# A change to a kernel

A Trainium2 kernel in Tile for eight cores. Each change is traced through the code before it is run; then its result is given, and at the end why.

## The inputs

From the reference program:

~~~python
kernel_name = 'mk_adj_preln_d1_adj_r2_1c4a02'
_drawn_inputs = setup_float32
def setup_float32(seed: int=0):
    np.random.seed(seed)
    _w = jnp.asarray
    def _rec_inputs():
        import jax
        import jax.numpy as jnp
        _gk = jax.random.key(0)
        x = 7.22e-05 + 1 * jax.random.normal(jax.random.fold_in(_gk, 1), (16, 512, 512), jnp.float32)
        _a = jax.random.bernoulli(jax.random.fold_in(_gk, 2), 0.03125, (16, 512, 512))
        _a = jnp.logical_or(_a, jnp.swapaxes(_a, -1, -2))
        _a = jnp.logical_or(_a, jnp.eye(512, dtype=bool))
        _af = _a.astype(jnp.float32)
        _af = _af * jax.random.uniform(jax.random.fold_in(_gk, 3), (16, 512, 512), jnp.float32, 0.05, 4.42607)
        adj = _af
        return (x, adj)
    x, adj = _rec_inputs()
    def _L0_gnn_setup():
        import jax, jax.numpy as jnp
        import numpy as np
        NUM_HEADS = 16
        key = jax.random.key(0)
        ks = jax.random.split(key, 7)
        B, N, D = (16, 256, 512)
        return {'x': jax.random.normal(ks[0], (B, N, D), dtype=jnp.float32), 'spatial_encoding': jax.random.normal(ks[1], (B, N, N), dtype=jnp.float32), 'edge_encoding': jax.random.normal(ks[2], (B, N, N), dtype=jnp.float32), 'Wq': jax.random.normal(ks[3], (D, D), dtype=jnp.float32) * D ** (-0.5), 'Wk': jax.random.normal(ks[4], (D, D), dtype=jnp.float32) * D ** (-0.5), 'Wv': jax.random.normal(ks[5], (D, D), dtype=jnp.float32) * D ** (-0.5), 'Wo': jax.random.normal(ks[6], (D, D), dtype=jnp.float32) * D ** (-0.5)}
    _L0_gnn_all = _L0_gnn_setup()
    _L0_gnn_in = {k: v for k, v in _L0_gnn_all.items() if k in ('Wq', 'Wk', 'Wv', 'Wo')}
    del _L0_gnn_all
    return {'x': x, 'adj': adj, 'L0_gnn_Wq': _L0_gnn_in['Wq'], 'L0_gnn_Wk': _L0_gnn_in['Wk'], 'L0_gnn_Wv': _L0_gnn_in['Wv'], 'L0_gnn_Wo': _L0_gnn_in['Wo']}
def setup_float32(seed=0):
    import zlib
    import numpy as np
    out = dict(_drawn_inputs(seed))
    spreads = {}
    factors = {'L0_gnn_Wq': 3.249, 'L0_gnn_Wk': 3.203}
    for name, (base, spread) in spreads.items():
        noise = np.random.default_rng([zlib.crc32(name.encode()), seed]).standard_normal(out[name].shape)
        drawn = base * np.exp(spread * noise) if base else spread * noise
        out[name] = jnp.asarray(drawn.astype(out[name].dtype))
    for name, factor in factors.items():
        out[name] = (out[name] * factor).astype(out[name].dtype)
    return out
def setup_inputs():
    return {k: jnp.asarray(v).astype(jnp.bfloat16) for k, v in setup_float32(0).items()}
~~~

## The kernel

This version passes the check below.

~~~python
import concourse.bass as bass
import concourse.mybir as mybir
import concourse.tile as tile
from concourse.libnrt import (
    PhysicalAddress,
    get_dma_mask_from_physical,
    logical_to_physical_core_id,
)
BF = mybir.dt.bfloat16
F32 = mybir.dt.float32
AF = mybir.ActivationFunctionType
ALU = mybir.AluOpType
ENG = mybir.EngineType
GUARD_ENGINES = [ENG.PE, ENG.Activation, ENG.DVE, ENG.Pool, ENG.SP]
WARM = 36
NB = 2
N = 512
D = 512
T = 4
G = 4
HPG = 4
HD = 32
SCALE = float(D) ** -0.5
EPS = 1e-5
NORM2 = 768.0
SUM_LO, SUM_HI = 2.4787522e-3, 2.3538527e17
SCHEDULE = [
    "D st 0 0", "D st 0 1", "D ag 0 0", "D ag 0 1", "D ve 0 0", "D st 0 2", "P wt q 0", "A wtE q 0",
    "D st 0 3", "D ag 0 2", "D ag 0 3", "P wt k 1", "D ve 0 1", "P wt k 3", "A wtE k 1", "D la 0 0",
    "P wt k 2", "D la 0 1", "A wtE k 3", "P ht 0 0", "D wtE k 2", "P wt q 1", "A htE 0 0",
    "D la 0 2", "P ht 0 1", "D la 0 3", "P wt q 3", "A wtE q 1", "D htE 0 1", "P ht 0 2",
    "A wtE q 3", "P ht 0 3", "D htE 0 2", "P at 0 2", "D htE 0 3", "P at 0 3", "A atE 0 2",
    "P at 0 1", "P q 0 1", "A atE 0 3", "A atE 0 1", "P k 0 1", "A qE 0 1", "P at 1 1", "D kE 0 1",
    "P at 1 2", "A atE 1 1", "P k 0 3", "A atE 1 2", "D st 1 0", "P wt o 2", "D kE 0 3", "P wt k 0",
    "A wtE o 2", "P q 0 0", "D wtE k 0", "D st 1 1", "P wt v 0", "D ag 1 0", "A qE 0 0", "D ag 1 1",
    "P wt v 1", "D ve 1 0", "P wt v 2", "A wtE v 0", "D wtE v 1", "P k 0 0", "D wtE v 2",
    "D st 1 2", "P wt o 0", "D st 1 3", "A kE 0 0", "P at 0 0", "P k 0 2", "D wtE o 0", "A atE 0 0",
    "D ag 1 2", "D ag 1 3", "A sq 0 0", "D sq 0 1", "P S 0", "P S 1", "D kE 0 2", "A exp 0",
    "P wt v 3", "P nm 0 0", "D ve 1 1", "D wtE v 3", "P wt o 1", "P wt o 3", "D nmE 0 0", "A exp 1",
    "D la 1 0", "P S 2", "D wtE o 3", "P v 0 2", "D la 1 1", "A exp 2", "D bias 0", "P S 3",
    "A wtE o 1", "P ht 1 1", "D vE 0 2", "P S 4", "A exp 3", "P v 0 3", "D htE 1 1", "D la 1 2",
    "A exp 4", "D bias 1", "P S 5", "P v 0 0", "A exp 5", "D vE 0 3", "P S 6", "D vE 0 0", "P S 7",
    "A exp 6", "P v 0 1", "D bias 2", "A exp 7", "P S 8", "D vE 0 1", "P wt q 2", "P ht 1 0",
    "A exp 8", "D wtE q 2", "P S 9", "D bias 3", "P q 0 3", "A exp 9", "P S 10", "D la 1 3",
    "A htE 1 0", "P pv 0 0 0 4 2 2", "D qE 0 3", "A exp 10", "D bias 4", "P S 11", "P ht 1 2",
    "A exp 11", "P pv 0 0 0 4 0 2", "D pvE 0 0 0 4 2 2", "P S 12", "D htE 1 2", "P S 13",
    "D pvE 0 0 0 4 0 2", "A exp 12", "P q 0 2", "D bias 5", "A exp 13", "P S 14", "P ht 1 3",
    "P v 1 2", "A exp 14", "D htE 1 3", "D bias 6", "A qE 0 2", "P S 15", "P q 1 0", "A exp 15",
    "D vE 1 2", "D sq 0 2", "P S 16", "P S 17", "D qE 1 0", "A exp 16", "P q 1 3", "D bias 7",
    "A exp 17", "P S 18", "P k 1 0", "D qE 1 3", "A exp 18", "D bias 8", "P S 19",
    "P pv 0 1 0 4 0 2", "A exp 19", "D kE 1 0", "P S 20", "D pvE 0 1 0 4 0 2", "P pv 0 1 0 4 2 2",
    "A exp 20", "D bias 9", "P S 21", "P k 1 2", "A exp 21", "D pvE 0 1 0 4 2 2", "P S 22",
    "D kE 1 2", "P S 23", "A exp 22", "P q 1 1", "D bias 10", "A exp 23", "P S 24", "P nm 0 1",
    "P v 1 0", "A exp 24", "D nmE 0 1", "D bias 11", "A qE 1 1", "P S 25", "P S 26", "D vE 1 0",
    "A exp 25", "P pv 0 2 0 4 2 2", "D sq 0 3", "A exp 26", "P at 1 0", "D pvE 0 2 0 4 2 2",
    "P S 27", "P nm 0 3", "P v 1 1", "A exp 27", "D nmE 0 3", "D bias 12", "A atE 1 0", "P S 28",
    "P S 29", "D vE 1 1", "A exp 28", "P nm 0 2", "P k 1 3", "D bias 13", "A exp 29", "P S 30",
    "D nmE 0 2", "D kE 1 3", "P at 1 3", "A exp 30", "P rw 0", "D bias 14", "P S 31", "P q 1 2",
    "A atE 1 3", "A exp 31", "D rwE 0", "D sq 1 0", "P S 32", "P rw 1", "D qE 1 2", "A exp 32",
    "P S 33", "D rwE 1", "P nm 1 0", "D bias 15", "P k 1 1", "A exp 33", "D nmE 1 0", "P S 34",
    "A kE 1 1", "D bias 16", "P S 35", "P pv 0 3 0 4 0 2", "A sq 1 1", "P pv 0 2 0 4 0 2",
    "D pvE 0 3 0 4 0 2", "A sq 1 2", "P nm 1 1", "D pvE 0 2 0 4 0 2", "A exp 34", "P v 1 3",
    "D nmE 1 1", "D sq 1 3", "A exp 35", "P S 36", "D vE 1 3", "P nm 1 2", "P nm 1 3", "A exp 36",
    "P ot 0 2 0 4", "D nmE 1 2", "D nmE 1 3", "D bias 17", "P S 37", "P fl", "P ot 0 1 0 4",
    "A exp 37", "P S 38", "D flE", "P pv 0 3 0 4 2 2", "A exp 38", "D otE 0 2 0 4", "X load",
    "D pvE 0 3 0 4 2 2", "P S 39", "A otE 0 1 0 4", "P S 40", "D bias 18", "P pv 1 0 0 2 0 4",
    "A exp 39", "P ot 0 3 0 4", "A exp 40", "D pvE 1 0 0 2 0 4", "P S 41", "P ot 0 0 0 4",
    "D otE 0 3 0 4", "A exp 41", "P ot 1 0 0 2", "D otE 0 0 0 4", "P S 42", "D otE 1 0 0 2", "X G",
    "A exp 42", "D bias 19", "D bias 20", "P S 43", "P S 44", "A exp 43", "P op 0 1 0", "A exp 44",
    "D bias 21", "P S 45", "P op 0 0 0", "A exp 45", "D opE 0 1 0", "P S 46", "D opE 0 0 0",
    "X ex 0", "P S 47", "A exp 46", "P op 0 2 0", "D bias 22", "A exp 47", "P S 48", "D opE 0 2 0",
    "P op 0 3 0", "A exp 48", "D bias 23", "P S 49", "P pv 1 2 0 2 0 4", "A exp 49", "D opE 0 3 0",
    "X ex 1", "P S 50", "D pvE 1 2 0 2 0 4", "P pv 1 3 0 2 0 4", "A exp 50", "D bias 24", "P S 51",
    "P ot 1 2 0 2", "A exp 51", "P S 52", "P pv 1 1 0 2 0 4", "D pvE 1 3 0 2 0 4", "A exp 52",
    "D otE 1 2 0 2", "P S 53", "D pvE 1 1 0 2 0 4", "P pv 1 0 2 1 0 4", "A exp 53", "P ot 1 3 0 2",
    "D pvE 1 0 2 1 0 4", "P S 54", "P ot 1 1 0 2", "D otE 1 3 0 2", "A exp 54", "P ot 1 0 2 1",
    "D otE 1 1 0 2", "P S 55", "D bias 25", "P op 1 1 0", "A exp 55", "D otE 1 0 2 1", "D bias 26",
    "P S 56", "P op 1 0 1", "A exp 56", "D opE 1 1 0", "D bias 27", "P S 57", "A opE 1 0 1",
    "X ex 2", "P S 58", "P pv 1 2 2 1 0 4", "A exp 57", "P pv 1 1 2 1 0 4", "D pvE 1 2 2 1 0 4",
    "P pv 1 3 2 1 0 4", "A exp 58", "D pvE 1 1 2 1 0 4", "P S 59", "D pvE 1 3 2 1 0 4",
    "P ot 1 2 2 1", "P ot 1 1 2 1", "A exp 59", "P S 60", "D otE 1 2 2 1", "D otE 1 1 2 1",
    "P ot 1 3 2 1", "D bias 28", "A exp 60", "P S 61", "D bias 29", "A exp 61", "P pv 1 0 3 1 0 4",
    "P S 62", "A otE 1 3 2 1", "D pvE 1 0 3 1 0 4", "P S 63", "A exp 62", "P pv 1 1 3 1 0 4",
    "D bias 30", "P op 1 2 1", "A exp 63", "D pvE 1 1 3 1 0 4", "D bias 31", "P pv 1 2 3 1 0 4",
    "A opE 1 2 1", "X ex 3", "P ot 1 0 3 1", "P ot 1 1 3 1", "A otE 1 0 3 1", "A otE 1 1 3 1",
    "D pvE 1 2 3 1 0 4", "P pv 1 3 3 1 0 4", "P ot 1 2 3 1", "D pvE 1 3 3 1 0 4", "D otE 1 2 3 1",
    "P ot 1 3 3 1", "D otE 1 3 3 1", "P op 1 3 0", "D opE 1 3 0", "X ex 4",
]
LOADS = "wq0 wk wq a0 x1a a1 wk0 wo wv x1b".split()
def input_shard_spec():
    ax = ("core_a", "core_b", "hbm")
    return {"x": (ax, None, None), "adj": (ax, None, None)}
def kernel(tc, ins, outs):
    nc = tc.nc
    out = outs[0]
    x, adj = ins["x"], ins["adj"]
    wins = {k: ins["L0_gnn_W" + k] for k in "qkvo"}
    with (
        tc.sbuf_pool(name="const", bufs=1) as cp,
        tc.sbuf_pool(name="work", bufs=2) as wp,
        tc.psum_pool(name="ps", bufs=3) as ps,
    ):
        idle = cp.tile([128, 128], BF, name="idle")
        nc.vector.memset(idle[:], 0.0)
        ident = cp.tile([128, 128], BF, name="ident")
        nc.gpsimd.memset(ident[:], 1.0)
        nc.gpsimd.affine_select(
            out=ident[:], in_=ident[:], compare_op=ALU.is_equal, fill=0.0,
            base=0, pattern=[[-1, 128]], channel_multiplier=1,
        )
        epsn = cp.tile([128, 1], F32, name="epsn")
        nc.gpsimd.memset(epsn[:], -0.5)
        chunks = [(0, 0, 2), (0, 2, 2), (1, 0, 2), (1, 2, 1), (1, 3, 1)]
        last_groups = [(1,), (2, 3), (4, 5), (6, 7)]
        recv = [cp.tile([128, 7, L * D], BF, name=f"recv{i}") for i, (_, _, L) in enumerate(chunks)]
        xs = [cp.tile([128, T, D], BF, name=f"xs{b}") for b in range(NB)]
        an = [cp.tile([128, T, N], BF, name=f"an{b}") for b in range(NB)]
        wn = {k: cp.tile([128, 4, D], BF, name=f"wn_{k}", tag="wn", bufs=4) for k in "qkvo"}
        wt = {k: cp.tile([128, 4, D], BF, name=f"wt_{k}") for k in "qkvo"}
        def load_x(b, ts, eng):
            eng.dma_start(
                out=xs[b][:, ts, :], in_=x[b].rearrange("(p t) d -> p t d", t=T)[:, ts, :]
            )
        def load_w(k, cs, eng):
            eng.dma_start(
                out=wn[k][:, cs, :], in_=wins[k].rearrange("(c p) d -> p c d", p=128)[:, cs, :]
            )
        def load_adj(b, eng):
            eng.dma_start(out=an[b][:], in_=adj[b].rearrange("(p t) m -> p t m", t=T))
        load_x(0, slice(0, 1), nc.sync)
        load_x(0, slice(1, 2), nc.scalar)
        load_x(0, slice(2, 3), nc.sync)
        load_x(0, slice(3, 4), nc.scalar)
        loads = {
            "x1a": lambda: load_x(1, slice(0, 2), nc.sync),
            "x1b": lambda: load_x(1, slice(2, 4), nc.sync),
            "a0": lambda: load_adj(0, nc.sync),
            "a1": lambda: load_adj(1, nc.sync),
            "wq0": lambda: load_w("q", slice(0, 1), nc.sync),
            "wk0": lambda: load_w("k", slice(0, 1), nc.sync),
            "wq": lambda: load_w("q", slice(1, 4), nc.sync),
            "wk": lambda: load_w("k", slice(1, 4), nc.sync),
            "wv": lambda: load_w("v", slice(0, 4), nc.sync),
            "wo": lambda: load_w("o", slice(0, 4), nc.sync),
        }
        for name in LOADS:
            loads[name]()
        va = [cp.tile([128, T, 16, HD + 1], BF, name=f"va{b}") for b in range(NB)]
        for b in range(NB):
            nc.gpsimd.memset(va[b][:, :, :, HD:HD + 1], 1.0)
        hT = [cp.tile([128, 4, N], BF, name=f"hT{b}") for b in range(NB)]
        ET = [cp.tile([128, T, N], BF, name=f"ET{b}") for b in range(NB)]
        qk = [cp.tile([128, G, 2, N], BF, name=f"qk{b}") for b in range(NB)]
        osb = [cp.tile([128, T, D], BF, name=f"osb{b}") for b in range(NB)]
        oT = [cp.tile([128, G, N], BF, name=f"oT{b}") for b in range(NB)]
        ok = cp.tile([128, NB, G * 32 + 3 * T], BF, name="ok")
        one = cp.tile([128, 1], BF, name="one")
        nc.gpsimd.memset(one[:], 1.0)
        two = cp.tile([128, 128], BF, name="two")
        nc.gpsimd.tensor_scalar(two[:], ident[:], 2.0, None, ALU.mult)
        hsel = cp.tile([128, 2, HPG], BF, name="hsel")
        nc.gpsimd.memset(hsel[:], 0.0)
        hmask = cp.tile([128, HPG], BF, name="hmask")
        nc.gpsimd.memset(hmask[:], 0.0)
        for h4 in range(HPG):
            r = slice(h4 * HD, (h4 + 1) * HD)
            nc.gpsimd.memset(hmask[r, h4:h4 + 1], 1.0)
            nc.gpsimd.memset(hsel[r, 0, h4:h4 + 1], 1.0 / (NORM2 * SCALE * SCALE))
            nc.gpsimd.memset(hsel[r, 1, h4:h4 + 1], 1.0 / NORM2)
        def m_tile(dt=F32):
            return ps.tile([128, 2048 // mybir.dt.size(dt)], dt, name="m", tag="m", bufs=4)
        held = {}
        def transpose_n(srcs):
            pt = m_tile(BF)
            for i, s in enumerate(srcs):
                nc.tensor.transpose(pt[:, i * 128:(i + 1) * 128], s, ident[:])
            n = len(srcs)
            return pt[:, :n * 128].rearrange("p (a b) -> p a b", a=n)
        def evac(eng, dst, src, scale=None):
            if eng == "A":
                if scale is None:
                    nc.scalar.copy(dst, src)
                else:
                    nc.scalar.mul(dst, src, scale)
            elif scale is None:
                nc.vector.tensor_copy(dst, src)
            else:
                nc.vector.tensor_scalar(dst, src, scale, None, ALU.mult)
        def wt_pe(k, eb):
            return transpose_n([wn[k][:, eb, dk * 128:(dk + 1) * 128] for dk in range(4)])
        def wt_ev(eng, pt, k, eb):
            evac(eng, wt[k][:, :, eb * 128:(eb + 1) * 128], pt)
        xh, st, mv, ve, rs = {}, {}, {}, {}, {}
        def ln_stats(b, t):
            if t == 0:
                xh[b] = wp.tile([128, T, D], BF, name="xh", tag="xh", bufs=1)
                st[b] = wp.tile([128, T, 6], F32, name="st")
                mv[b] = wp.tile([128, T, 2], F32, name="mv")
                ve[b] = wp.tile([128, T], F32, name="ve")
                rs[b] = wp.tile([128, T], F32, name="rs")
            nc.vector.bn_stats(st[b][:, t, :], xs[b][:, t, :])
        def ln_aggr(b, t):
            nc.vector.bn_aggr(mv[b][:, t, :], st[b][:, t, :])
        def ln_scale(b, half):
            h = slice(2 * half, 2 * half + 2)
            nc.vector.tensor_scalar(ve[b][:, h], mv[b][:, h, 1], EPS, None, ALU.add)
            nc.gpsimd.tensor_tensor(rs[b][:, h], ve[b][:, h], epsn[:].to_broadcast([128, 2]), ALU.pow)
        def ln_apply(b, t):
            nc.vector.tensor_scalar(
                xh[b][:, t, :], xs[b][:, t, :], mv[b][:, t, 0:1], rs[b][:, t:t + 1],
                ALU.subtract, ALU.mult,
            )
        def ht_pe(b, t):
            return transpose_n([xh[b][:, t, dk * 128:(dk + 1) * 128] for dk in range(4)])
        def ht_ev(eng, pt, b, t):
            dst = hT[b][:, :, t * 128:(t + 1) * 128]
            if eng == "A":
                nc.scalar.activation(dst, pt, AF.Relu)
            else:
                nc.vector.tensor_scalar(dst, pt, 0.0, None, ALU.max)
        def at_pe(b, t):
            cols = an[b][:].rearrange("p t (q u) -> p t u q", u=T)
            return transpose_n([cols[:, tt, t, :] for tt in range(T)])
        def at_ev(eng, pt, b, t):
            nc.scalar.activation(
                ET[b][:, t, :].rearrange("p (a c) -> p a c", a=4), pt, AF.Exp, scale=2.0
            )
        def proj(k, b, g):
            pm = m_tile()
            for dk in range(4):
                nc.tensor.matmul(
                    pm[:], lhsT=wt[k][:, dk, g * 128:(g + 1) * 128], rhs=hT[b][:, dk, :],
                    start=dk == 0, stop=dk == 3,
                )
            return pm
        def q_ev(eng, pm, b, g):
            evac(eng, qk[b][:, g, 0, :], pm[:], SCALE)
        def k_ev(eng, pm, b, g):
            evac(eng, qk[b][:, g, 1, :], pm[:])
        def v_pe(b, t):
            pm = m_tile()
            for dk in range(4):
                nc.tensor.matmul(
                    pm[:], lhsT=hT[b][:, dk, t * 128:(t + 1) * 128], rhs=wt["v"][:, dk, :],
                    start=dk == 0, stop=dk == 3,
                )
            return pm
        def v_ev(eng, pm, b, t):
            evac(eng, va[b][:, t, :, :HD], pm[:].rearrange("p (h d) -> p h d", d=HD))
        NV = 32
        RING = 9
        ring = cp.tile([128, 4 * RING, 512], BF, name="ring")
        visits = [(0, g, 0, 4, u) for g in range(G) for u in range(4)]
        visits += [(1, g, t0, L, u) for t0, L in ((0, 2), (2, 1), (3, 1)) for g in range(G)
                   for u in range(L)]
        slot = {}
        for i, v in enumerate(visits):
            slot[v] = (i % RING) * 4
        def scores(k):
            S = ps.tile([128, 2, 512], F32, name="S", tag="S", bufs=2)
            units = (2 * k, 2 * k + 1)
            for i in range(4):
                for n, un in enumerate(units):
                    b, g, t0, L, u = visits[un // 4]
                    h4, W = un % 4, 128 * L
                    per = 512 // W
                    if i >= per:
                        continue
                    mt = u * per + i
                    r = slice(h4 * HD, (h4 + 1) * HD)
                    nc.tensor.matmul(
                        S[:, n, i * W:(i + 1) * W],
                        lhsT=qk[b][r, g, 1, mt * 128:(mt + 1) * 128],
                        rhs=qk[b][r, g, 0, t0 * 128:t0 * 128 + W],
                        start=True, stop=True, tile_position=(h4 * HD, 0),
                    )
            return S
        def expo(S, k):
            s0 = (2 * k) % (4 * RING)
            nc.scalar.activation(ring[:, s0:s0 + 2, :], S[:], AF.Exp)
        def bias(i):
            b, g, t0, L, u = visits[i]
            W = 128 * L
            per = 512 // W
            s0 = slot[b, g, t0, L, u]
            P = ring[:, s0:s0 + 4, :].rearrange("p h (i w) -> p h i w", w=W)
            e = ET[b][:, u * per:(u + 1) * per, t0 * 128:t0 * 128 + W]
            nc.vector.tensor_tensor(
                P, P, e.unsqueeze(1).to_broadcast([128, HPG, per, W]), ALU.mult
            )
        def pv_pe(b, g, t0, L, h0, nh):
            per = 4 // L
            om = m_tile()
            ov = om[:, :L * nh * (HD + 1)].rearrange("p (l j c) -> p l j c", l=L, j=nh)
            for l in range(L):
                for j in range(nh):
                    for mt in range(T):
                        s0 = slot[b, g, t0, L, mt // per] + h0 + j
                        w0 = (mt % per) * 128 * L + l * 128
                        nc.tensor.matmul(
                            ov[:, l, j, :],
                            lhsT=ring[:, s0, w0:w0 + 128],
                            rhs=va[b][:, mt, g * HPG + h0 + j, :],
                            start=mt == 0, stop=mt == T - 1,
                        )
            return ov
        def pv_ev(eng, ov, b, g, t0, L, h0, nh):
            rec = wp.tile([128, L, nh, 1], F32, name="rec", tag="rec", bufs=4)
            c0 = (g * HPG + h0) * HD
            nc.vector.reciprocal(rec[:], ov[:, :, :, HD:HD + 1])
            nc.vector.tensor_tensor(
                osb[b][:, t0:t0 + L, c0:c0 + nh * HD].rearrange("p l (j c) -> p l j c", j=nh),
                ov[:, :, :, :HD], rec[:].to_broadcast([128, L, nh, HD]), ALU.mult,
            )
        def ot_pe(b, g, t0, L):
            return transpose_n([osb[b][:, t0 + l, g * 128:(g + 1) * 128] for l in range(L)])
        def ot_ev(eng, pt, b, g, t0, L):
            evac(eng, oT[b][:, g, t0 * 128:(t0 + L) * 128].rearrange("p (a c) -> p a c", a=L), pt)
        def op_pe(b, t, add):
            pm = m_tile()
            for g in range(G):
                nc.tensor.matmul(
                    pm[:], lhsT=oT[b][:, g, t * 128:(t + 1) * 128], rhs=wt["o"][:, g, :],
                    start=g == 0, stop=g == G - 1 and not add,
                )
            if add:
                nc.tensor.matmul(pm[:], lhsT=ident[:], rhs=xs[b][:, t, :], start=False, stop=True)
            return pm
        def op_ev(eng, pm, b, t, add):
            if add:
                evac(eng, osb[b][:, t, :], pm[:])
            else:
                nc.vector.tensor_tensor(osb[b][:, t, :], pm[:], xs[b][:, t, :], ALU.add)
        sq = {}
        def square(eng, b, g):
            sq[b, g] = wp.tile([128, 2, N], BF, name="sq", tag="sq", bufs=2)
            if eng == "A":
                nc.scalar.activation(sq[b, g][:], qk[b][:, g], AF.Square)
            else:
                nc.vector.tensor_tensor(sq[b, g][:], qk[b][:, g], qk[b][:, g], ALU.mult)
        def nm_pe(b, g):
            pm = m_tile()
            pv = pm[:, :32].rearrange("p (j t h) -> p j t h", j=2, t=T)
            for j in range(2):
                for t in range(T):
                    nc.tensor.matmul(
                        pv[:, j, t, :], lhsT=sq[b, g][:, j, t * 128:(t + 1) * 128],
                        rhs=hsel[:, j, :], start=True, stop=True,
                    )
            return pm
        def nm_ev(eng, pm, b, g):
            nc.vector.tensor_scalar(ok[:, b, g * 32:(g + 1) * 32], pm[:, :32], 1.0, None, ALU.is_le)
        def rw_pe(b):
            pm = m_tile()
            for t in range(T):
                for mt in range(T):
                    nc.tensor.matmul(
                        pm[:, t:t + 1], lhsT=ET[b][:, mt, t * 128:(t + 1) * 128], rhs=one[:],
                        start=mt == 0, stop=mt == T - 1,
                    )
            return pm
        def rw_ev(eng, pm, b):
            c = G * 32
            for i, (v, op) in enumerate(
                ((SUM_LO, ALU.is_ge), (SUM_HI, ALU.is_le), (float(N), ALU.not_equal))
            ):
                nc.vector.tensor_scalar(
                    ok[:, b, c + i * T:c + (i + 1) * T], pm[:, :T], v, None, op
                )
        flag = cp.tile([1, 1], mybir.dt.int32, name="flag")
        CHECKS = NB * (G * 32 + 3 * T)
        def fl_pe():
            pm = m_tile()
            nc.tensor.matmul(
                pm[0:1, :CHECKS], lhsT=one[:], rhs=ok[:].rearrange("p b c -> p (b c)"),
                start=True, stop=True,
            )
            return pm
        def fl_ev(eng, pm):
            low = wp.tile([1, 1], F32, name="low")
            nc.vector.tensor_reduce(
                out=low[:], in_=pm[0:1, :CHECKS], op=ALU.min, axis=mybir.AxisListType.X
            )
            nc.vector.tensor_scalar(flag[:], low[:], 127.5, None, ALU.is_lt)
        def safe_attention(b, room, more):
            ast, kst, pr = room[:, 0, :], room[:, 1, :], room[:, 2, :]
            pT = room[:, 3, :].rearrange("p (a c) -> p a c", a=T)
            of, qm = more[:, 0, :], more[:, 1, :128]
            vst = more[:, 1, 128:128 + T * (HD + 1)].rearrange("p (t c) -> p t c", t=T)
            hi = wp.tile([128, 4], F32, name="hi", tag="hi", bufs=1)
            with tc.For_i(0, T, 1) as nt:
                nc.vector.tensor_copy(
                    ast.rearrange("p (u q) -> p u q", u=T),
                    an[b][:, bass.ds(nt, 1), :].rearrange("p one (q u) -> p (one u) q", u=T),
                )
                with tc.For_i(0, G, 1) as g:
                    nc.scalar.copy(
                        kst, qk[b][:, bass.ds(g, 1), 1, :].rearrange("p one n -> p (one n)")
                    )
                    with tc.For_i(0, HPG, 1) as h4:
                        nc.vector.tensor_tensor(
                            qm,
                            qk[b][:, bass.ds(g, 1), 0, bass.ds(nt * 128, 128)].rearrange(
                                "p one n -> p (one n)"
                            ),
                            hmask[:, bass.ds(h4, 1)].to_broadcast([128, 128]), ALU.mult,
                        )
                        nc.scalar.copy(
                            vst, va[b][:, :, bass.ds(g * HPG + h4, 1), :].rearrange(
                                "p t one c -> p t (one c)"
                            ),
                        )
                        sm = m_tile()
                        nc.tensor.matmul(sm[:], lhsT=two[:], rhs=ast, start=True, stop=False)
                        nc.tensor.matmul(sm[:], lhsT=qm, rhs=kst, start=False, stop=True)
                        nc.vector.tensor_reduce(
                            out=hi[:, 0:1], in_=sm[:], op=ALU.max, axis=mybir.AxisListType.X
                        )
                        nc.vector.tensor_reduce(
                            out=hi[:, 1:2], in_=sm[:], op=ALU.min, axis=mybir.AxisListType.X
                        )
                        nc.vector.tensor_scalar(hi[:, 3:4], hi[:, 0:1], -1.0, None, ALU.mult)
                        nc.scalar.activation(pr, sm[:], AF.Exp, bias=hi[:, 3:4])
                        nc.vector.tensor_scalar(hi[:, 0:1], hi[:, 0:1], 0.0, None, ALU.not_equal)
                        nc.vector.tensor_scalar(hi[:, 1:2], hi[:, 1:2], 0.0, None, ALU.not_equal)
                        nc.vector.tensor_tensor(hi[:, 2:3], hi[:, 0:1], hi[:, 1:2], ALU.max)
                        pt = transpose_n([pr[:, mt * 128:(mt + 1) * 128] for mt in range(T)])
                        nc.vector.tensor_copy(pT, pt)
                        om = m_tile()
                        for mt in range(T):
                            nc.tensor.matmul(
                                om[:, :HD + 1], lhsT=pT[:, mt, :], rhs=vst[:, mt, :],
                                start=mt == 0, stop=mt == T - 1,
                            )
                        nc.vector.reciprocal(hi[:, 0:1], om[:, HD:HD + 1])
                        nc.vector.tensor_scalar(
                            of[:, bass.ds((g * HPG + h4) * HD, HD)], om[:, :HD],
                            hi[:, 0:1], hi[:, 2:3], ALU.mult, ALU.mult,
                        )
                pt = transpose_n([of[:, g * 128:(g + 1) * 128] for g in range(G)])
                nc.vector.tensor_copy(pT, pt)
                pm = m_tile()
                for g in range(G):
                    nc.tensor.matmul(
                        pm[:], lhsT=pT[:, g, :], rhs=wt["o"][:, g, :],
                        start=g == 0, stop=g == G - 1,
                    )
                row = xs[b][:, bass.ds(nt, 1), :].rearrange("p one d -> p (one d)")
                nc.vector.tensor_tensor(row, pm[:], row, ALU.add)
        bad = []
        def load_flag():
            bad.append(nc.values_load(flag[0:1, 0:1], engines=GUARD_ENGINES))
        def guard():
            with tc.If(bad[0] != 0):
                room = wp.tile([128, 4, D], BF, name="room", tag="xh", bufs=1)
                more = wp.tile([128, 2, N], BF, name="more", tag="sq", bufs=2)
                for b in range(NB):
                    safe_attention(b, room, more)
                    nc.vector.memset(oT[b][:], 0.0)
                b = NB - 1
                nc.vector.memset(osb[b][:], 0.0)
                nc.vector.memset(va[b][:, :, :, :HD], 0.0)
                nc.vector.memset(qk[b][:], 0.0)
                nc.vector.memset(ET[b][:], 1.0)
                nc.vector.memset(ring[:], 1.0)
                for key, S in held.items():
                    assert key[0] == "S", key
                    nc.vector.memset(S[:], 0.0)
        with tc.collective(
            replica_groups=[list(range(8))], shared_outs=[r[:] for r in recv],
            sems=len(chunks) - 1 + len(last_groups),
        ) as cc:
            def exchange(ci):
                b, t0, L = chunks[ci]
                mine = osb[b][:, t0:t0 + L, :].rearrange("p t d -> p (t d)")
                for arm in tc.SwitchCoreId([ENG.Pool, ENG.SP], n=128):
                    lead = arm.logical - arm.logical % 8
                    root = logical_to_physical_core_id(lead, arm.node_id_4)
                    groups = [tuple(range(1, 8))] if ci < len(chunks) - 1 else last_groups
                    if arm.logical == lead:
                        rows = out.rearrange("(r b) (p t) d -> r b p t d", b=NB, t=T)
                        nc.gpsimd.dma_start(
                            out=rows[0, b, :, t0:t0 + L, :], in_=osb[b][:, t0:t0 + L, :]
                        )
                        if ci == 0:
                            cc.wait_entry_barrier(synchronizes=[])
                        for i, ranks in enumerate(groups):
                            total = 0
                            for r in ranks:
                                other = logical_to_physical_core_id(lead + r, arm.node_id_4)
                                total += bin(get_dma_mask_from_physical(other, root)).count("1")
                            first, last = ranks[0] - 1, ranks[-1]
                            cc.wait_inc(cc.sems[ci + i], total, acquire=[recv[ci][:, first:last, :]])
                            for r in ranks:
                                nc.sync.dma_start(
                                    out=rows[r, b, :, t0:t0 + L, :],
                                    in_=recv[ci][:, r - 1, :].rearrange("p (t d) -> p t d", t=L),
                                )
                    else:
                        pa = PhysicalAddress.from_phys(root, node_id=arm.node_id_4)
                        rank = arm.logical - lead
                        i = [rank in ranks for ranks in groups].index(True)
                        cc.remote_dma(
                            recv[ci][:, rank - 1, :], mine,
                            remote_sem=cc.sems[ci + i], pid=pa.pnc, routing_id=pa.rid,
                            dma_engine_mask=get_dma_mask_from_physical(int(arm) % 128, root),
                        )
            starts = {
                "wt": wt_pe, "at": at_pe, "ht": ht_pe, "v": v_pe, "pv": pv_pe, "ot": ot_pe,
                "op": op_pe, "S": scores, "nm": nm_pe, "rw": rw_pe, "fl": fl_pe,
                "q": lambda b, g: proj("q", b, g), "k": lambda b, g: proj("k", b, g),
            }
            ends = {
                "wt": wt_ev, "at": at_ev, "ht": ht_ev, "v": v_ev, "pv": pv_ev, "ot": ot_ev,
                "op": op_ev, "q": q_ev, "k": k_ev, "nm": nm_ev, "rw": rw_ev, "fl": fl_ev,
            }
            others = {"st": ln_stats, "ag": ln_aggr, "ve": ln_scale, "la": ln_apply, "bias": bias, "ex": exchange, "G": guard, "load": load_flag}
            with tc.manual_schedule(engines={ENG.PE, ENG.DVE, ENG.Activation}):
                warm = m_tile()
                for _ in range(WARM):
                    nc.tensor.matmul(warm[:, :128], lhsT=idle[:], rhs=idle[:], start=True, stop=True)
                for step in SCHEDULE:
                    eng, name, *args = step.split()
                    args = tuple(int(a) if a.isdigit() else a for a in args)
                    if name == "exp":
                        expo(held.pop(("S",) + args), *args)
                    elif name in starts:
                        held[(name,) + args] = starts[name](*args)
                    elif name == "sq":
                        square(eng, *args)
                    elif name in others:
                        others[name](*args)
                    else:
                        ends[name[:-1]](eng, held.pop((name[:-1],) + args), *args)
~~~

## The check

Each version is built for the chip and then run in the instruction-level simulator with its race detector on. The run must end, and the outputs must be finite and agree with the reference within bounds. A version can fail by a data race, a semaphore race, a deadlock, NaN or inf, wrong values, a read of memory that it has not written, or a refusal by the build. The simulator fills memory that was never written with NaN and refuses most reads of bytes that still belong to an earlier tile. Tile gives a tile its slot at its first write; tiles of one tag take their slots in the order in which the code first writes them, while other ready work may be reordered; a deadlock over slots is found when the kernel is built.

## Change 1, to the kernel above

~~~diff
--- before.py
+++ after.py
@@ -86,7 +86,7 @@
     "D pvE 1 2 3 1 0 4", "P pv 1 3 3 1 0 4", "P ot 1 2 3 1", "D pvE 1 3 3 1 0 4", "D otE 1 2 3 1",
     "P ot 1 3 3 1", "D otE 1 3 3 1", "P op 1 3 0", "D opE 1 3 0", "X ex 4",
 ]
-LOADS = "wq0 wk wq a0 x1a a1 wk0 wo wv x1b".split()
+LOADS = "wq0 wk0 wq wk a0 wv x1a x1b a1 wo".split()
 def input_shard_spec():
     ax = ("core_a", "core_b", "hbm")
     return {"x": (ax, None, None), "adj": (ax, None, None)}
@@ -115,7 +115,7 @@
         recv = [cp.tile([128, 7, L * D], BF, name=f"recv{i}") for i, (_, _, L) in enumerate(chunks)]
         xs = [cp.tile([128, T, D], BF, name=f"xs{b}") for b in range(NB)]
         an = [cp.tile([128, T, N], BF, name=f"an{b}") for b in range(NB)]
-        wn = {k: cp.tile([128, 4, D], BF, name=f"wn_{k}", tag="wn", bufs=4) for k in "qkvo"}
+        wn = {k: cp.tile([128, 4, D], BF, name=f"wn_{k}", tag="wn", bufs=3) for k in "qkvo"}
         wt = {k: cp.tile([128, 4, D], BF, name=f"wt_{k}") for k in "qkvo"}
         def load_x(b, ts, eng):
             eng.dma_start(
@@ -288,6 +288,10 @@
             nc.vector.tensor_tensor(
                 P, P, e.unsqueeze(1).to_broadcast([128, HPG, per, W]), ALU.mult
             )
+            if i in (3, 9, 20):
+                t = wp.tile([128, 2048], BF, name="tt", tag="tt", bufs=1)
+                nc.gpsimd.tensor_tensor(t[:, :1024].rearrange("p (h w) -> p h w", h=2).rearrange("p h (i w) -> p h i w", w=W), P[:, 0:2], e.unsqueeze(1).to_broadcast([128, 2, per, W]), ALU.mult)
+                nc.gpsimd.tensor_tensor(t[:, 1024:], t[:, :1024], t[:, :1024], ALU.mult)
         def pv_pe(b, g, t0, L, h0, nh):
             per = 4 // L
             om = m_tile()
~~~

### Trace

1. The diff, hunk by hunk.
   - `LOADS` is reordered to `wq0 wk0 wq wk a0 wv x1a x1b a1 wo`. It touches the order of first writes to `xs`, `an` and the four `wn` tiles on the sync queue.
   - Tag `wn` in pool `const` goes from `bufs=4` to `bufs=3`. Four tiles, `wn_q`, `wn_k`, `wn_v` and `wn_o`, now share three slots of 4·512·2 = 4096 bytes per partition.
   - `bias(i)` gains, for i = 3, 9 and 20, a tile `tt` of 2048 BF (4096 bytes, one slot in `work`) and two GpSimd products. These read `P` (ring) and `e` (ET), then `t` itself.

2. Are all loads still issued? The old list has ten names: wq0, wk, wq, a0, x1a, a1, wk0, wo, wv, x1b. The new list has the same ten, each once. `wq0` plus `wq` cover chunks 0 and 1:4, `wk0` plus `wk` likewise, and `wv` and `wo` cover 0:4. No byte is left unwritten by the list itself. Closed.

3. Space: `wn` gives back 4096 bytes and `tt` takes 4096, so the sum per partition is unchanged from the passing version. Closed by 4·4096 = 3·4096 + 4096.

4. Slots of tag `wn`. First writes come in code order: `wq0` gives q slot 0, `wk0` gives k slot 1, and `wv` gives v slot 2. `wo` comes last and is the first write of `wn_o`, the fourth tile on three slots. It needs one of q, k or v to be released, and a release depends on all accessors of that tile. The readers are the transposes in `wt_pe`: `transpose_n([wn[k][:, eb, ...])`, one step per chunk `eb`. Each tile has four `P wt` steps.

5. Is any of the three tiles finished before `wn_o` is first read? The order of the `P wt` steps in `SCHEDULE` is:
   - q 0, k 1, k 3, k 2, q 1, q 3, **o 2**, k 0, v 0, v 1, v 2, o 0, v 3, o 1, o 3, q 2.
   - The text around the first `o` step is `"P k 0 3", "A atE 1 2", "D st 1 0", "P wt o 2", "D kE 0 3", "P wt k 0"`.
   - At `P wt o 2`, q has had 0, 1 and 3, with `P wt q 2` still to come (after `"A exp 8"`'s neighbours, far later). k has had 1, 2 and 3, with `P wt k 0` two entries later. v has had no reader at all; its last is `P wt v 3`.
   
   So none of the three is released by then.

6. Can PE step past `P wt o 2`? The steps run under `tc.manual_schedule(engines={ENG.PE, ENG.DVE, ENG.Activation})`, which names PE, so its instructions keep the written order. The Trainium skill states that matmuls start and complete in program order, and a transpose is such a matmul. The earliest possible release is k's, at `P wt k 0`, which stands behind `P wt o 2` on PE.
   
   The chain is: `P wt o 2` waits on the `wo` DMA; the `wo` DMA waits on a slot; the slot waits on `P wt k 0` (or `v 3`, or `q 2`); each of those waits for PE to pass `P wt o 2`. This is a cycle. Choosing another victim does not help, since all three last readers lie behind it.

7. Does the reordered `LOADS` avoid or worsen this? `wo` is last on the sync list, so the other nine loads are issued ahead of it, and PE does reach `P wt o 2`. Putting another weight last would change which tile waits, but as written the order leaves `o` fourth, and the cycle stays.

8. The GpSimd lines. For i = 3, `visits[3]` is (0,0,0,4,3): W = 512, per = 1. The view of `t[:, :1024]` is [128,2,1,512], matching `P[:, 0:2]` and the broadcast `e`. For i = 9, the visit is (0,2,0,4,1), with the same shapes. For i = 20, the entry is the fifth of batch 1, (1,2,0,2,0): W = 256, per = 2, shape [128,2,2,256]. All operands are SBUF and bf16, so GpSimd's lack of a PSUM port does not matter.

9. Ordering of these lines: `P` was just written by the DVE product, and Tile's access history orders the Pool read after it and the next `expo` write into that ring slot after the read. The second product reads `t[:, :1024]`, written by the first in full, and writes the disjoint upper half. `tt` reuse with one slot waits only on earlier Pool work, which depends on nothing later. Nothing reads `t` afterwards, so values are unaffected. Closed.

10. Weighing: the GpSimd additions and the load list close. The `wn` slot cycle is certain on every schedule that keeps PE's written order, and Tile's slot allocation meets it before any simulation. The forecast is a deadlock over slots, found at build.

Verdict before the run: it deadlocks (chance of passing: 3 in 100).

### Result

The version deadlocked.

~~~text
concourse.bass_interp.DeadlockException: Deadlock detected!
Tile wn_o_122 (needed by I-140, InstDMACopy from kernel.py::125) is waiting for a slot of tag 'wn' of pool 'const' (bufs=3); all of that tag's slots are held by wn_k_120, wn_q_119, wn_v_121.
If the tiles on a line above must be live at the same time, raise bufs= for their tag or give some of them another tag.
Core 0, ins I-355, InstMatmult from kernel.py::176 deadlocked waiting for instruction I-140, InstDMACopy from kernel.py::125 to complete in instruction I-355
Core 0, ins I-356, InstMatmult from kernel.py::176 deadlocked waiting for instruction I-140, InstDMACopy from kernel.py::125 to complete in instruction I-356
Core 0, ins I-356, InstMatmult from kernel.py::176 deadlocked waiting for instruction I-355, InstMatmult from kernel.py::176 to start in instruction I-356
Core 0, ins I-357, InstMatmult from kernel.py::176 deadlocked waiting for instruction I-356, InstMatmult from kernel.py::176 to start in instruction I-357
Core 0, ins I-358, InstMatmult from kernel.py::176 deadlocked waiting for instruction I-356, InstMatmult from concourse/kernel
~~~

## Trying a fix

Steps 4 to 6 found it: the message's I-140 is the `wo` load needing `wn_o_122`, and I-355 its waiting reader, likely `P wt o 2`. Exchanging that step with `P wt k 0` lets `wn_k_120` be released first, keeping `bufs=3`.

~~~diff
--- before.py
+++ after.py
@@ -32,5 +32,5 @@
     "A wtE q 3", "P ht 0 3", "D htE 0 2", "P at 0 2", "D htE 0 3", "P at 0 3", "A atE 0 2",
     "P at 0 1", "P q 0 1", "A atE 0 3", "A atE 0 1", "P k 0 1", "A qE 0 1", "P at 1 1", "D kE 0 1",
-    "P at 1 2", "A atE 1 1", "P k 0 3", "A atE 1 2", "D st 1 0", "P wt o 2", "D kE 0 3", "P wt k 0",
+    "P at 1 2", "A atE 1 1", "P k 0 3", "A atE 1 2", "D st 1 0", "P wt k 0", "D kE 0 3", "P wt o 2",
     "A wtE o 2", "P q 0 0", "D wtE k 0", "D st 1 1", "P wt v 0", "D ag 1 0", "A qE 0 0", "D ag 1 1",
     "P wt v 1", "D ve 1 0", "P wt v 2", "A wtE v 0", "D wtE v 1", "P k 0 0", "D wtE v 2",
~~~

After the exchange the k chunks 1, 3, 2, 0 are all read before `P wt o 2`, so the `wo` load gets a slot without needing a later PE step. The four `m` slots still suffice, since both evacuations stay behind their producers and at most four tiles are held. Space does not change. The remaining risk is a second fault in the GpSimd products, which the build-time deadlock would have hidden; their shapes and values look sound. Chance of passing: 90 in 100.

The patched version passed the check.

The run confirms that with `"P wt k 0"` ahead of `"P wt o 2"` the three `wn` slots suffice; it ran in the simulator, not on a chip. The patch cures the fault and keeps every line of the change. The `wo` load must wait for the release of an earlier `wn` tile because of the change's own `bufs=3`; the exchange only lets `wn_k` be that tile. Another place would be `LOADS`: with `wv` written fourth, k's last read already precedes `"P wt v 0"` (not run).

## Why change 1 failed

The deciding rule, from slot allocation in Tile and borne out by the message: a tile beyond its tag's `bufs` is written only after an earlier tile of the tag is released, so that tile's last reader must not stand behind the new tile's first reader on an engine with fixed order. Before the change, `bufs=4` gave each of the four weights its own slot, so no order of `LOADS` or of the `P wt` steps could close a cycle over them.

On a chip. The build stops while the instructions are being ordered, so no program exists and nothing reaches a chip.

The trace in hindsight. Steps 4 to 6 decided it, and a recount of the sixteen `P wt` steps agrees. One position is false: step 5 puts `P wt q 2` "after `"A exp 8"`'s neighbours"; it stands before `"A exp 8"`, between `"D vE 0 1"` and `"P ht 1 0"`. The cycle is unaffected.

Step 7 is incomplete: it leaves open which fourth tile would wait harmlessly, and it does not weigh another order of the PE steps. The patched version shows that such an order can open the cycle: with three slots and the new `LOADS` kept, exchanging two PE steps was enough. Step 6 took the fixed PE order from the call to `manual_schedule`, whose engine set names PE; the waits of I-356 on I-355 and of I-357 on I-356 to start agree with it, but show it only for these instructions.

The first run stopped at the build, before the GpSimd lines were simulated. The patched version ran them unchanged and passed, which agrees with steps 3, 8 and 9.

To carry over. When `bufs` of a tag drops below its tile count or the loads are reordered, list the tiles by first write and check, for the n-th one past the slots, that the last readers of n earlier tiles precede its own first reader on the fixed engine order, since the tiles take their slots in the order of first writes.
